# A change to a kernel

A Trainium2 kernel in raw Bass. Each change is traced through the code before it is run; then its result is given, and at the end why.

## The inputs

From the reference program:

~~~python
kernel_name = 'mk_xattn_ffn_d1_seqx_r8_a7a450'
~~~

The reference program's inputs, by name, type and shape:

~~~text
x: float32 [16, 128, 256]
ctx_1024: float32 [16, 128, 128]
L0_xattn_Wq: float32 [256, 2048]
L0_xattn_Wk: float32 [128, 2048]
L0_xattn_Wv: float32 [128, 2048]
L0_xattn_Wo: float32 [2048, 256]
L0_xattn_gq: float32 [128]
L0_xattn_gk: float32 [128]
L0_ffn_w_gate: float32 [1024, 256]
L0_ffn_w_up: float32 [1024, 256]
L0_ffn_w_down: float32 [256, 1024]
L0_ffn_ln_weight: float32 [1024]
~~~

## The kernel

This version passes the check below. Parts that the changes do not touch are left out, as marked.

~~~python
from contextlib import ExitStack
import concourse.bass as bass
from concourse import mybir
from concourse.alu_op_type import AluOpType as ALU
F32 = mybir.dt.float32
F16 = mybir.dt.float16
ACT = mybir.ActivationFunctionType
AX_X = mybir.AxisListType.X
ABSMAX = bass.bass_isa.ReduceOp.absmax
RADD = bass.bass_isa.ReduceOp.add
P = 128
B, SQ, DM = 16, 128, 256
SKV, CD = 128, 128
H, D = 16, 128
INNER = H * D
FF = 1024
KT = DM // P
G, HG = 4, 4
GW = HG * D
NT = B * G
FJ = FF // P
ATT_EPS = 1e-5
LN_EPS = 1e-5
# ... lines 24 to 31 left out
K_SCALE = 256.0
P_SCALE = 32768.0
# ... lines 34 to 39 stand in the diff
    with stack:
        def sb(name, shape, dt=F32):
            return stack.enter_context(nc.sbuf_tensor(name, shape, dt))
        def pb(name, shape, dt=F32):
            return stack.enter_context(nc.psum_tensor(name, shape, dt))
        def sem(name):
            return stack.enter_context(nc.semaphore(name))
        xs = sb("xs", [P, B, DM])
# ... lines 48 to 51 left out
        cs = sb("cs", [P, 2, B, CD], F16)
        As = sb("As", [P, 2, H, DM], F16)
        stage = sb("stage", [P, 6144])
        wq_f = stage[:, 0:KT * INNER].rearrange("p (k n) -> p k n", k=KT)
        wk_f = stage[:, KT * INNER:6144]
        raw = sb("raw", [P, 4096])
        cT_f = raw[:, 0:B * SKV]
        c_f = raw[:, B * SKV:4096].rearrange("p (b n) -> p b n", b=B)
        A_raw = sb("A_raw", [P, H * DM])
        A_f = A_raw[:, :].rearrange("p (h n) -> p h n", h=H)
        wvo = sb("wvo", [P, 6144])
        wvT_f = wvo[:, 0:H * CD].rearrange("p (h c) -> p h c", h=H)
        wo_f = wvo[:, H * CD:6144].rearrange("p (h n) -> p h n", h=H)
        ident = sb("ident", [P, P], F16)
        ones = sb("ones", [P, 2], F16)
        gqk = sb("gqk", [P, 2])
        st6 = sb("st6", [P, B, 6])
        mv = sb("mv", [P, B, 2])
# ... lines 70 to 78 stand in the diff
        gcol = sb("gcol", [P, 1])
        epsq = sb("epsq", [P, 1])
# ... lines 81 to 95 left out
        rq = sb("rq", [P, 4, HG])
        smax = sb("smax", [P, 2, HG])
        nbias = sb("nbias", [P, 2, HG])
        pe = wvo[:, 3 * 2 * GW:4 * 2 * GW].rearrange("p (s n) -> p s n", s=2)
        psm = sb("psm", [P, 2, HG])
        rinv = sb("rinv", [P, 2, HG])
# ... lines 102 to 109 stand in the diff
        KB, QB = KQ[:, 0:GW], KQ[:, GW:2 * GW]
        SB, OB = SO[:, 0:GW], SO[:, GW:2 * GW]
        TK = pb("TK", [P, 2 * GW], F16)
# ... lines 113 to 118 stand in the diff
        cT_in = sem("cT_in")
        c_in = sem("c_in")
        wvo_in = sem("wvo_in")
# ... lines 122 to 128 left out
        amax_ok = sem("amax_ok")
        gmax_ok = sem("gmax_ok")
        scales_ok = sem("scales_ok")
        h_ok = sem("h_ok")
        hhi_ok = sem("hhi_ok")
        hlo_ok = sem("hlo_ok")
        hT_ps = sem("hT_ps")
# ... lines 136 to 143 stand in the diff
        A_hi = sem("A_hi")
        A_lo = sem("A_lo")
# ... lines 146 to 149 left out
        kn_ok = sem("kn_ok")
# ... lines 151 to 153 left out
        kT_ok = sem("kT_ok")
        q_ps = sem("q_ps")
        qhi_ok = sem("qhi_ok")
        qlo_ok = sem("qlo_ok")
# ... lines 158 to 161 left out
        rq_ok = sem("rq_ok")
        s_ps = sem("s_ps")
        smax_ok = sem("smax_ok")
        nb_ok = sem("nb_ok")
        exp_ok = sem("exp_ok")
# ... lines 167 to 171 left out
        pT_ok = sem("pT_ok")
        o_ps = sem("o_ps")
        ohi_ok = sem("ohi_ok")
        olo_ok = sem("olo_ok")
        e_ps = sem("e_ps")
        x1_ok = sem("x1_ok")
        absum = sb("absum", [P, 3])
# ... lines 179 to 192 left out
        fvar = sb("fvar", [P, B])
# ... lines 194 to 206 left out
        wsum_ok = sem("wsum_ok")
# ... lines 208 to 210 left out
        wc_ok = sem("wc_ok")
        lnr_in = sem("lnr_in")
        f_st = sem("f_st")
        f_va = sem("f_va")
        f_rs = sem("f_rs")
# ... lines 216 to 238 left out
        f_hT = sem("f_hT")
        f_y = sem("f_y")
# ... lines 241 to 255 stand in the diff
            return G * b + g if isinstance(b, int) else -1
        def batch(b, g, off):
            return b + (g - off) // G
        def need(eng, s, b, g, off, back=0):
            k = g - off + 1 - back
            if isinstance(b, int):
                if G * b + k > 0:
                    eng.wait_ge(s, G * b + k)
            else:
                eng.wait_ge(s, b * G + k)
        def pairs(matmul, out, left, right, start, stop):
            for n, (i, j) in enumerate(((0, 0), (0, 1), (1, 0))):
                last = matmul(out, lhsT=left(i), rhs=right(j), start=start and n == 0, stop=stop and n == 2)
            return last
        def heads(ap):
            return ap.rearrange("p (h n) -> p h n", h=HG)
# ... lines 272 to 275 left out
        def group_cols(g):
            return slice(g * GW, (g + 1) * GW)
        splits = [(lambda i: cTs[:, i, 0:512], cT_f[:, 0:512], 1)]
        for g in range(G):
# ... lines 280 to 288 stand in the diff
                sp.dma_start(xs[:, 4 * i:4 * i + 4, :],
                             x[4 * i:4 * i + 4].rearrange("b p n -> p b n")).then_inc(x_in[i], 16)
            sp.dma_start(wk_f, wk).then_inc(wk_in, 16)
            sp.dma_start(wvT_f, wvT.rearrange("(h d) c -> d h c", d=D)).then_inc(wvo_in, 16)
            sp.dma_start(wo_f, wo.rearrange("(h d) n -> d h n", d=D)).then_inc(wvo_in, 16)
            sp.dma_start(c_f, ctx.rearrange("b p n -> p b n")).then_inc(c_in, 16)
            sp.wait_ge(w_lo, W_SPLIT)
# ... lines 296 to 302 stand in the diff
                sp.dma_start(out[t], fo[:, t % 2, :]).then_inc(stored[t % 2], 16)
            for i in range(2):
                sp.wait_ge(stored[i], 16 * B // 2)
        @block.gpsimd
        def _(pool):
            pool.memset(ident[:, :], 0.0).then_inc(pchain, 1)
            pool.memset(negh[:, :], -0.5).then_inc(consts, 1)
# ... lines 310 to 312 left out
            pool.affine_select(out=ident[:, :], in_=ident[:, :], compare_op=ALU.not_equal, fill=1.0,
                               base=0, pattern=[[-1, P]], channel_multiplier=1).then_inc(consts, 1)
# ... lines 315 to 322 stand in the diff
                    need(pool, qse_ok, b, g, 2)
# ... lines 324 to 335 stand in the diff
                    need(pool, pT_ps, b, g, 4, 2)
                    pool.tensor_tensor(phl[:, s, 1, :], pn[:, s, :], phl[:, s, 0, :],
                                       ALU.subtract).then_inc(plo_ok, 1)
                if live(b, g, 0):
                    s = g % 2
                    need(pool, kse_ok, b, g, 0)
# ... lines 342 to 359 stand in the diff
                    need(pool, f_hr, b, g, 3, 2)
                    pool.tensor_tensor(hw[:, s, :], hh[:, s, :], lnr, ALU.mult).then_inc(f_hw, 1)
                    need(pool, f_va2, b, g, 3)
# ... lines 363 to 369 stand in the diff
            act.dma_start(gqk[:, 0:1], gq).then_inc(g_in, 16)
            act.dma_start(gqk[:, 1:2], gk).then_inc(g_in, 16)
            act.dma_start(wq_f, wq.rearrange("(k p) n -> p k n", p=P)).then_inc(wq_in, 16)
            def copy_scaled(o, i, s):
# ... lines 374 to 382 stand in the diff
                act.copy(hT[:, :, :, b * SQ:(b + 1) * SQ],
# ... lines 384 to 409 stand in the diff
                    need(act, s_ps, b, g, 0, 4)
                    copy_scaled(qhl[:, g, 0, :], QB, gcol[:, 0:1])
                    need(act, qslo_ok, b, g, 0, 2)
# ... lines 413 to 418 stand in the diff
                        c = slice(h * D, (h + 1) * D)
                        ins = act.activation(kjunk[:, s, c], KB[:, c], ACT.Square, accum_out=kss[:, s, h:h + 1])
                    ins.then_inc(ksq_ok, 1)
                if live(b, g, AT_O):
                    s = (g - AT_O) % 2
                    need(act, o_ps, b, g, AT_O)
                    need(act, e_ps, b, g, AT_O, 2)
                    act.activation(ohl[:, s, 0, :], OB, ACT.Copy, scale=O_SHIFT).then_inc(ohi_ok, 1)
                if live(b, g, 1):
                    s = (g - 1) % 2
                    need(act, kn_ok, b, g, 1)
                    need(act, kT_ps, b, g, 1, 2)
                    act.copy(khl[:, s, 0, :], kn[:, s, :]).then_inc(khi_ok, 1)
                if live(b, g, AT_S):
                    s = (g - AT_S) % 2
                    need(act, nb_ok, b, g, AT_S)
                    need(act, pn_ok, b, g, AT_S, 2)
                    for h in range(HG):
                        c = slice(h * SKV, (h + 1) * SKV)
                        ins = act.activation(pe[:, s, c], SB[:, c], ACT.Exp,
# ... lines 439 to 451 stand in the diff
                    need(act, f_hh, b, g, 3)
                    need(act, f_va2, b, g, 3, 4)
                    act.activation(hjunk[:, s, :], hh[:, s, :], ACT.Square,
                                   accum_out=hss[:, r, :]).then_inc(f_sq, 1)
                if live(b, g, AT_GU, B):
                    r = (g - AT_GU) % SLOTS
                    need(act, f_gu, b, g, AT_GU)
                    need(act, f_hh, b, g, AT_GU, 1)
                    act.activation(sil, KQ[:, :], ACT.Silu, scale=xcg[:, r, 0:1]).then_inc(f_sil, 1)
                if live(b, g, 4, B):
                    s, r = (g - 4) % 2, (g - 4) % SLOTS
                    need(act, f_s2, b, g, 4)
                    need(act, f_hq, b, g, 4, 2)
                    act.activation(hr[:, s, :], hw[:, s, :], ACT.Identity, scale=hfa[:, r, :],
                                   bias=roundc[:, 0:1]).then_inc(f_hr, 1)
                if live(b, g, AT_HT, B):
                    s = (g - AT_HT) % 2
                    need(act, f_hT_ps, b, g, AT_HT)
                    need(act, f_y, b, g, AT_HT, 2)
                    act.copy(hqT[:, s, :, :], TP[:, :].rearrange("p (j n) -> p j n", j=FJ)).then_inc(f_hT, 1)
                if live(b, g, 0, B):
                    s, r = g % 2, g % SLOTS
                    need(act, f_sx, b, g, 0)
# ... lines 475 to 481 stand in the diff
            def link(ins):
                count[0] += 1
                ins.then_inc(chain, 1)
                dve.wait_ge(chain, count[0])
            for i in range(4):
                dve.wait_ge(x_in[i], 16)
                for b in range(4 * i, 4 * i + 4):
                    ins = dve.bn_stats(st6[:, b, :], xs[:, b, :])
            link(ins)
            for b in range(B):
                ins = dve.bn_aggr(mv[:, b, :], st6[:, b, :])
            link(ins)
            dve.tensor_scalar(rstd[:, :], mv[:, :, 1], LN_EPS, None, ALU.add).then_inc(stats, 1)
            dve.wait_ge(g_in, 32)
            link(dve.tensor_tensor(gg[:, :], gqk[:, 0:1], gqk[:, 1:2], ALU.mult))
            dve.tensor_reduce(amax[:, 3:4], gg[:, :], axis=AX_X, op=ALU.max, apply_absolute_value=True)
            dve.wait_ge(cT_in, 16)
# ... lines 499 to 521 stand in the diff
            link(dve.tensor_scalar(scl[:, :], tmp[:, 4:8], TOP, None, ALU.mult))
            link(dve.tensor_scalar(epsk[:, :], scl[:, 1:2], scl[:, 2:3], None, ALU.mult))
            dve.tensor_scalar(epsq[:, :], scl[:, 0:1], scl[:, 0:1], Q_EPS * 2.0 ** -19, ALU.mult, ALU.mult)
# ... lines 525 to 530 stand in the diff
                    dst, src, n = splits[i]
                    dve.wait_ge(w_hi, i + 1)
# ... lines 533 to 559 stand in the diff
                    dve.reciprocal(rinv[:, s, :], psm[:, s, :]).then_inc(rinv_ok, 1)
                if live(b, g, 5):
# ... lines 562 to 564 left out
                    dve.tensor_copy(pT[:, s, :, :], TP[:, :].rearrange("p (a n) -> p a n", a=2)).then_inc(pT_ok, 1)
                if live(b, g, 4):
                    s = (g - 4) % 2
                    need(dve, rinv_ok, b, g, 4)
                    need(dve, plo_ok, b, g, 4, 2)
# ... lines 570 to 575 stand in the diff
                if live(b, g, 0):
                    s = g % 2
                    need(dve, qsq_ok, b, g, 0)
# ... lines 579 to 588 stand in the diff
                    dve.scalar_tensor_tensor(out=ohl[:, s, 1, :], in0=OB, scalar=O_SHIFT,
                                             in1=ohl[:, s, 0, :], op0=ALU.mult,
                                             op1=ALU.subtract).then_inc(olo_ok, 1)
                if live(b, g, AT_TK):
                    s = (g - AT_TK) % 2
# ... lines 594 to 608 stand in the diff
                    need(dve, klo_ok, b, g, 0, 2)
                    dve.tensor_tensor(heads(kn[:, s, :]), heads(KB), spread(rk[:, s, :], D),
                                      ALU.mult).then_inc(kn_ok, 1)
                if live(b, g, AT_SSQ):
# ... lines 613 to 615 left out
                    dve.tensor_scalar(qse[:, s, :], MB[:, 0:HG], epsq[:, 0:1], mulq[:, 0:1],
                                      ALU.add, ALU.mult).then_inc(qse_ok, 1)
                if (g - AT_E) % G == G - 1 and live(b, g, AT_E):
                    bb = batch(b, g, AT_E)
                    need(dve, e_ps, b, g, AT_E)
                    dve.scalar_tensor_tensor(out=xs[:, bb, :], in0=EB[:, 0:DM], scalar=osc[:, 0:1],
                                             in1=xs[:, bb, :], op0=ALU.mult, op1=ALU.add).then_inc(x1_ok, 1)
                if (g - AT_E - 1) % G == G - 1 and live(b, g, AT_E + 1):
# ... lines 624 to 652 stand in the diff
                    dve.tensor_reduce(ham[:, r, :], hw[:, s, :], axis=AX_X, op=ALU.max,
                                      apply_absolute_value=True).then_inc(f_hm, 1)
                if live(b, g, 1, B):
# ... lines 656 to 658 left out
                    dve.tensor_scalar(fxq[:, s, :], fxr[:, s, :], -ROUND, None, ALU.add).then_inc(f_xq, 1)
                if live(b, g, 4, B):
# ... lines 661 to 663 left out
                    dve.tensor_scalar(hcl[:, r, :], ham[:, r, :], hrr[:, r, :], 1e-5,
                                      ALU.mult, ALU.max).then_inc(f_hc, 1)
# ... lines 666 to 707 left out
                if live(b, g, 0, B):
# ... lines 709 to 712 left out
                    dve.tensor_scalar(xsc[:, r, :], xin[:, r, :], 127.0, None, ALU.mult).then_inc(f_sx, 1)
                if live(b, g, AT_GU, B):
# ... lines 715 to 718 left out
                    dve.scalar_tensor_tensor(out=hh[:, s, :], in0=SO[:, :], scalar=xcg[:, r, 1:2], in1=sil,
                                             op0=ALU.mult, op1=ALU.mult).then_inc(f_hh, 1)
                if live(b, g, AT_T, B):
# ... lines 722 to 724 left out
                    dve.tensor_copy(fxT[:, s, :, :],
                                    TK[:, 0:2 * P].rearrange("p (k n) -> p k n", k=KT)).then_inc(f_xT, 1)
                if live(b, g, 4, B):
                    s = (g - 4) % 2
# ... lines 729 to 737 stand in the diff
                if b >= 2:
                    te.wait_ge(hT_ok, b - 1)
                bank = (TK, TP)[b % 2]
# ... lines 741 to 759 stand in the diff
                        te.wait_ge(w_lo, 3 + 2 * g)
                    if now(b, g) == G:
                        te.wait_ge(w_lo, CT_SPLIT)
                    tok = bass.ds(b * SKV, SKV)
                    need(te, qlo_ok, b, g, 0, 1)
                    for h in range(HG):
                        c = slice((g * HG + h) * D, (g * HG + h + 1) * D)
                        for k in range(KT):
# ... lines 768 to 781 stand in the diff
                        ins = pairs(te.matmul, EB[:, 0:DM],
                                    lambda i: ohl[:, s, i, h * SQ:(h + 1) * SQ],
                                    lambda j: As[:, j, gi * HG + h, :],
                                    gi == 0 and h == 0, gi == G - 1 and h == HG - 1)
                    ins.then_inc(e_ps, 1)
# ... lines 787 to 793 stand in the diff
                          True, True).then_inc(o_ps, 1)
                if live(b, g, AT_TK):
# ... lines 796 to 798 left out
                    for a in range(2):
                        for h in range(HG):
                            c = a * GW + h * P
                            ins = te.transpose(TK[:, c:c + P], khl[:, s, a, h * P:(h + 1) * P], ident[:, :])
                    ins.then_inc(kT_ps, 1)
# ... lines 804 to 813 left out
                if live(b, g, AT_TP):
# ... lines 815 to 817 left out
                    for a in range(2):
                        for h in range(HG):
                            c = a * GW + h * P
                            ins = te.transpose(TP[:, c:c + P], phl[:, s, a, h * P:(h + 1) * P], ident[:, :])
                    ins.then_inc(pT_ps, 1)
                if live(b, g, AT_SSQ):
# ... lines 824 to 826 left out
                    for h in range(HG):
                        for a in range(2):
# ... lines 829 to 837 stand in the diff
                    need(te, f_hh, b, g, AT_GU, 1)
                    for banks, w in ((KQ, wgq), (SO, wuq)):
                        for i in range(2):
                            for k in range(KT):
                                ins = te.matmul(banks[:, i * 512:(i + 1) * 512], lhsT=fxT[:, s, k, :],
                                                rhs=w[:, k, i * 512:(i + 1) * 512],
                                                start=k == 0, stop=k == KT - 1)
                    ins.then_inc(f_gu, 1)
                if live(b, g, AT_HT, B):
                    s = (g - AT_HT) % 2
                    need(te, f_hq, b, g, AT_HT)
                    need(te, f_hT, b, g, AT_HT, 1)
                    for j in range(FJ):
                        ins = te.transpose(TP[:, j * P:(j + 1) * P], hq[:, s, j * P:(j + 1) * P], ident[:, :])
                    ins.then_inc(f_hT_ps, 1)
                if live(b, g, AT_T, B):
                    s = (g - AT_T) % 2
                    need(te, f_xq, b, g, AT_T)
                    need(te, f_xT, b, g, AT_T, 1)
                    for k in range(KT):
                        ins = te.transpose(TK[:, k * P:(k + 1) * P], fxq[:, s, k * P:(k + 1) * P], ident[:, :])
                    ins.then_inc(f_xT_ps, 1)
                if live(b, g, AT_DN, B):
                    s = (g - AT_DN) % 2
                    need(te, f_hT, b, g, AT_DN)
                    need(te, f_out, b, g, AT_DN, 1)
                    for j in range(FJ):
# ... lines 865 to 871 stand in the diff
    import numpy as np
# ... lines 873 to 892 left out
    args = [nc.dram_tensor(k, v.shape, mybir.dt.from_np(v.dtype), kind="ExternalInput").ap()
            for k, v in arrays.items()]
    args.append(nc.dram_tensor("out_0", _OUT, F32, kind="ExternalOutput").ap())
# ... lines 896 to 898 left out
~~~

## The check

Each version is built for the chip and then run in the instruction-level simulator with its race detector on. The run must end, and the outputs must be finite and agree with the reference within bounds. A version can fail by a data race, a semaphore race, a deadlock, NaN or inf, wrong values, a read of memory that it has not written, or a refusal by the build. The simulator fills memory that was never written with NaN and refuses most reads of bytes that still belong to an earlier tile.

## Change 1, to the kernel above

~~~diff
--- before.py
+++ after.py
@@ -34,6 +34,11 @@
 O_SHIFT = 2.0 ** -12
 AT_SSQ, AT_TK, AT_S, AT_TP, AT_O, AT_E = 1, 2, 3, 4, 5, 6
 AT_T, AT_GU, AT_HT, AT_DN = 1, 2, 5, 6
+FFN_AT = NT + AT_O - AT_GU
+PREP_AT = NT - G
+LN_SLOTS = 4
+WVO_AT = 12
+W_CHUNKS = 12
 SLOTS = 4
 def build_program(nc, x, ctx, ctxT, wq, wk, wvT, wo, gq, gk, wgT, wuT, wdT, lnw, out):
     stack = ExitStack()
@@ -70,9 +75,11 @@
         rstd = sb("rstd", [P, B])
         negh = sb("negh", [P, 16])
         amax = sb("amax", [P, 4])
+        wmax = sb("wmax", [P, W_CHUNKS])
         gmax = sb("gmax", [P, 4])
         scl = sb("scl", [P, 4])
-        amaxA = sb("amaxA", [P, 1])
+        amaxA = sb("amaxA", [P, 4])
+        gmaxA4 = sb("gmaxA4", [P, 4])
         gmaxA = sb("gmaxA", [P, 1])
         sclA = sb("sclA", [P, 1])
         gg = sb("gg", [P, 1])
@@ -102,8 +109,9 @@
         pn = wvo[:, 4 * 2 * GW:5 * 2 * GW].rearrange("p (s n) -> p s n", s=2)
         phl = sb("phl", [P, 2, 2, GW], F16)
         pT = sb("pT", [P, 2, 2, GW], F16)
-        hf = phl[:, 0, :, :].rearrange("p a n -> p (a n)").bitcast(F32).rearrange("p (s n) -> p s n", s=2)
-        hs = phl[:, 1, :, :].rearrange("p s (a n) -> p s a n", a=2)
+        hf = A_raw[:, 0:LN_SLOTS * DM].rearrange("p (s n) -> p s n", s=LN_SLOTS)
+        hs = A_raw[:, LN_SLOTS * DM:2 * LN_SLOTS * DM].bitcast(F16).rearrange(
+            "p (s a n) -> p s a n", s=LN_SLOTS, a=2)
         ohl = sb("ohl", [P, 2, 2, GW], F16)
         KQ = pb("KQ", [P, 2 * GW])
         SO = pb("SO", [P, 2 * GW])
@@ -113,6 +121,7 @@
         TP = pb("TP", [P, 2 * GW], F16)
         EB = pb("EB", [P, 512])
         MB = pb("MB", [P, 512])
+        A_banks = (SB, OB, EB[:, :], MB[:, :], KB, QB)
         x_in = [sem(f"x_in{i}") for i in range(4)]
         wq_in = sem("wq_in")
         wk_in = sem("wk_in")
@@ -136,8 +145,10 @@
         hT_ok = sem("hT_ok")
         w_hi = sem("w_hi")
         w_lo = sem("w_lo")
+        c_hi = sem("c_hi")
+        c_lo = sem("c_lo")
         A_ps = sem("A_ps")
-        A_cp = sem("A_cp")
+        A_cp = [sem(f"A_cp{i}") for i in range(2)]
         Amax_ok = sem("Amax_ok")
         AgM_ok = sem("AgM_ok")
         Ascl_ok = sem("Ascl_ok")
@@ -241,15 +252,23 @@
         f_out = sem("f_out")
         stored = [sem(f"stored{i}") for i in range(2)]
         block = stack.enter_context(nc.Block())
-        def steps(eng, step, n, last):
-            for b in (0, 1):
+        def straight(step, lo, hi):
+            for s in range(lo, hi):
+                step(s // G, s % G)
+        def steps(eng, step, ffn):
+            straight(step, 0, 2 * G)
+            with eng.Fori(2, B - 1) as b:
                 for g in range(G):
                     step(b, g)
-            with eng.Fori(2, n) as b:
+            straight(step, NT - G, FFN_AT)
+            for s in range(G):
+                step((FFN_AT + s) // G, (FFN_AT + s) % G)
+                ffn(0, s)
+            straight(ffn, G, 2 * G)
+            with eng.Fori(2, B // G) as b:
                 for g in range(G):
-                    step(b, g)
-            for s in range(n * G, n * G + last + 1):
-                step(s // G, s % G)
+                    ffn(b, g)
+            straight(ffn, B, B + AT_DN)
         def live(b, g, off, n=NT):
             return not isinstance(b, int) or 0 <= G * b + g - off < n
         def now(b, g):
@@ -280,9 +299,9 @@
             splits.append((part("k", group_cols(g)), wk_f[:, group_cols(g)], 2))
             splits.append((part("q", group_cols(g)), wq_f[:, :, group_cols(g)], 0))
         splits.append((lambda i: cTs[:, i, 512:B * SKV], cT_f[:, 512:B * SKV], 1))
-        splits.append((lambda i: cs[:, i, :, :], c_f[:, :, :], 1))
-        SPLIT_AT = {-1: (0, 3), 0: (3, 5), 1: (5, 7), 2: (7, 9), 3: (9, 10), 4: (10, 11)}
-        W_SPLIT, CT_SPLIT, C_SPLIT = 9, 10, 11
+        SPLIT_AT = {-1: (0, 3), 0: (3, 5), 1: (5, 7), 2: (7, 9), 3: (9, 10)}
+        W_SPLIT, CT_SPLIT = 9, 10
+        ln_parts = (slice(0, B - 1), slice(B - 1, B))
         @block.sync
         def _(sp):
             for i in range(4):
@@ -296,7 +315,8 @@
             for c, n, w in ((0, KT, wgT), (2048, KT, wuT), (4096, FJ, wdT)):
                 sp.dma_start(stage[:, c:c + 2048].rearrange("p (k n) -> p k n", k=n),
                              w.rearrange("(k p) n -> p k n", p=P)).then_inc(ffn_in, 16)
-            sp.wait_ge(w_lo, C_SPLIT)
+            sp.wait_ge(w_lo, CT_SPLIT)
+            sp.wait_ge(c_lo, 1)
             sp.dma_start(lnr, lnw.to_broadcast([P, FF])).then_inc(lnr_in, 16)
             for t in range(B):
                 sp.wait_ge(f_out, t + 1)
@@ -315,8 +335,18 @@
             pool.wait_ge(consts, 4)
             pool.wait_ge(stats, 1)
             pool.tensor_tensor(rstd[:, :], rstd[:, :], negh[:, 0:B], ALU.pow).then_inc(rstd_ok, 1)
+            for b in range(B):
+                pool.wait_ge(hhi_ok, b + 1)
+                s = b % LN_SLOTS
+                pool.tensor_tensor(hs[:, s, 1, :], hf[:, s, :], hs[:, s, 0, :], ALU.subtract).then_inc(hlo_ok, 1)
             pool.wait_ge(amax_ok, 1)
             pool.partition_all_reduce(gmax[:, :], amax[:, :], P, ABSMAX).then_inc(gmax_ok, 1)
+            pool.wait_ge(scales_ok, 1)
+            pool.wait_ge(c_in, 16)
+            pool.tensor_scalar(cs[:, 0, :, :], c_f, scl[:, 1:2], None, ALU.mult).then_inc(c_hi, 1)
+            pool.wait_ge(c_hi, 1)
+            pool.scalar_tensor_tensor(out=cs[:, 1, :, :], in0=c_f, scalar=scl[:, 1:2], in1=cs[:, 0, :, :],
+                                      op0=ALU.mult, op1=ALU.subtract).then_inc(c_lo, 1)
             def step(b, g):
                 if live(b, g, 2):
                     s = (g - 2) % 2
@@ -324,12 +354,14 @@
                     need(pool, exp_ok, b, g, 2, 4)
                     pool.tensor_tensor(rq[:, (g - 2) % 4, :], qse[:, s, :], negh[:, 0:HG],
                                        ALU.pow).then_inc(rq_ok, 1)
+                if live(b, g, 2):
+                    s = (g - 2) % 2
                     need(pool, khi_ok, b, g, 2)
                     pool.tensor_tensor(khl[:, s, 1, :], kn[:, s, :], khl[:, s, 0, :],
                                        ALU.subtract).then_inc(klo_ok, 1)
                 if now(b, g) == 2:
-                    pool.wait_ge(Amax_ok, 1)
-                    pool.partition_all_reduce(gmaxA[:, :], amaxA[:, :], P, ABSMAX).then_inc(AgM_ok, 1)
+                    pool.wait_ge(Amax_ok, 2)
+                    pool.partition_all_reduce(gmaxA4[:, :], amaxA[:, :], P, ABSMAX).then_inc(AgM_ok, 1)
                 if live(b, g, 4):
                     s = (g - 4) % 2
                     need(pool, phi_ok, b, g, 4)
@@ -342,18 +374,23 @@
                     need(pool, kn_ok, b, g, 0, 2)
                     pool.tensor_tensor(rk[:, s, :], kse[:, s, :], negh[:, 0:HG],
                                        ALU.pow).then_inc(rk_ok, 1)
+                if live(b, g, 0):
+                    s = g % 2
                     need(pool, qsq_ok, b, g, 0)
                     need(pool, ssq_ps, b, g, 0, 2)
                     pool.tensor_tensor(qshl[:, s, 1, :], qsq[:, s, :], qshl[:, s, 0, :],
                                        ALU.subtract).then_inc(qslo_ok, 1)
-                if now(b, g) == NT:
-                    pool.wait_ge(wsum_ok, 1)
+                if now(b, g) == PREP_AT:
+                    pool.wait_ge(wsum_ok, 3)
                     pool.partition_all_reduce(gsum[:, :], absum[:, :], P, RADD).then_inc(wgs_ok, 1)
-            steps(pool, step, B, AT_E)
-            pool.wait_ge(f_va, 1)
-            pool.tensor_tensor(fvar[:, :], fvar[:, :], negh[:, 0:B], ALU.pow).then_inc(f_rs, 1)
-            pool.wait_ge(lnr_in, 16)
             def ffn(b, g):
+                for i, c in enumerate(ln_parts):
+                    if now(b, g) == i * G:
+                        pool.wait_ge(f_va, i + 1)
+                        pool.tensor_tensor(fvar[:, c], fvar[:, c], negh[:, c], ALU.pow).then_inc(f_rs, 1)
+                if now(b, g) == 3:
+                    pool.wait_ge(lnr_in, 16)
+                    pool.wait_ge(wc_ok, 6)
                 if live(b, g, 3, B):
                     s, r = (g - 3) % 2, (g - 3) % SLOTS
                     need(pool, f_hh, b, g, 3)
@@ -363,7 +400,7 @@
                     need(pool, f_s2, b, g, 3, 4)
                     pool.tensor_tensor(hrr[:, r, :], hva[:, r, :], negh[:, 0:1],
                                        ALU.pow).then_inc(f_rr, 1)
-            steps(pool, ffn, B // G, AT_DN)
+            steps(pool, step, ffn)
         @block.scalar
         def _(act):
             act.dma_start(cT_f, ctxT).then_inc(cT_in, 16)
@@ -374,9 +411,9 @@
                 return act.activation(o, i, ACT.Copy, scale=s)
             def h_high(b):
                 act.wait_ge(h_ok, b + 1)
-                if b >= 2:
-                    act.wait_ge(hT_ps, b - 1)
-                act.copy(hs[:, b % 2, 0, :], hf[:, b % 2, :]).then_inc(hhi_ok, 1)
+                if b >= LN_SLOTS:
+                    act.wait_ge(hT_ps, b - LN_SLOTS + 1)
+                act.copy(hs[:, b % LN_SLOTS, 0, :], hf[:, b % LN_SLOTS, :]).then_inc(hhi_ok, 1)
             def h_out(b):
                 act.wait_ge(hT_ps, b + 1)
                 bank = (TK, TP)[b % 2]
@@ -384,26 +421,29 @@
                          bank[:, 0:512].rearrange("p (a k n) -> p a k n", a=2, k=KT)).then_inc(hT_ok, 1)
             for b in range(B):
                 h_high(b)
-                if b >= 1:
-                    h_out(b - 1)
+                if b >= 2:
+                    h_out(b - 2)
+            h_out(B - 2)
             h_out(B - 1)
-            for i in range(H // 2):
-                act.wait_ge(A_ps, i + 1)
-                bank = (KB, QB, SB, OB)[i % 4]
-                act.copy(A_f[:, 2 * i:2 * i + 2, :],
-                         bank.rearrange("p (h n) -> p h n", h=2)).then_inc(A_cp, 1)
+            def wvo_out(lo, hi):
+                for i in range(lo, hi, 2):
+                    act.wait_ge(A_ps, i + 1)
+                    act.copy(A_f[:, 2 * i:2 * i + 2, :],
+                             A_banks[i % 6].rearrange("p (h n) -> p h n", h=2)).then_inc(A_cp[0], 1)
+            wvo_out(0, 4)
             act.wait_ge(scales_ok, 1)
             def split(at):
                 for dst, src, n in splits[slice(*SPLIT_AT.get(at, (0, 0)))]:
-                    if at == 4:
-                        act.wait_ge(c_in, 16)
                     copy_scaled(dst(0), src, scl[:, n:n + 1]).then_inc(w_hi, 1)
             split(-1)
+            wvo_out(4, 8)
             def step(b, g):
-                split(now(b, g) if now(b, g) in range(5) else None)
-                if now(b, g) == 4:
+                if now(b, g) in SPLIT_AT:
+                    split(now(b, g))
+                if now(b, g) in range(4, 8):
                     act.wait_ge(Ascl_ok, 1)
-                    copy_scaled(As[:, 0, :, :], A_f, sclA[:, 0:1]).then_inc(A_hi, 1)
+                    hg = slice(g * HG, (g + 1) * HG)
+                    copy_scaled(As[:, 0, hg, :], A_f[:, hg, :], sclA[:, 0:1]).then_inc(A_hi, 1)
                 if live(b, g, 0):
                     s = g % 2
                     need(act, q_ps, b, g, 0)
@@ -413,6 +453,8 @@
                     act.activation(qsq[:, s, :], QB, ACT.Square, scale=SQ_SHIFT)
                     need(act, ssq_ps, b, g, 0, 2)
                     act.activation(qshl[:, s, 0, :], QB, ACT.Square, scale=SQ_SHIFT).then_inc(qsq_ok, 1)
+                if live(b, g, 0):
+                    s = g % 2
                     need(act, k_ps, b, g, 0)
                     need(act, kse_ok, b, g, 0, 2)
                     for h in range(HG):
@@ -439,13 +481,12 @@
                                              scale=rq[:, (g - AT_S) % 4, h:h + 1],
                                              bias=nbias[:, s, h:h + 1], accum_out=psm[:, s, h:h + 1])
                     ins.then_inc(exp_ok, 1)
-                if NT <= now(b, g) < NT + 6:
-                    i = G * b + g - NT
+                if PREP_AT < now(b, g) <= PREP_AT + 6:
+                    i = G * b + g - PREP_AT - 1
                     c = slice(i * 1024, (i + 1) * 1024)
                     act.wait_ge(wscl_ok, 1)
                     act.activation(stage[:, c], stage[:, c], ACT.Identity, scale=winv[:, i // 2:i // 2 + 1],
                                    bias=roundc[:, 0:1]).then_inc(wr_ok, 1)
-            steps(act, step, B, AT_E)
             def ffn(b, g):
                 if live(b, g, 3, B):
                     s, r = (g - 3) % 2, (g - 3) % SLOTS
@@ -475,7 +516,7 @@
                     need(act, f_xq, b, g, 0, 2)
                     act.activation(fxr[:, s, :], fx[:, s, :], ACT.Identity, scale=xsc[:, r, :],
                                    bias=roundc[:, 0:1]).then_inc(f_xr, 1)
-            steps(act, ffn, B // G, AT_DN)
+            steps(act, step, ffn)
         @block.vector
         def _(dve):
             count = [0]
@@ -499,23 +540,24 @@
             dve.tensor_reduce(amax[:, 1:2], cT_f, axis=AX_X, op=ALU.max, apply_absolute_value=True)
             dve.wait_ge(rstd_ok, 1)
             link(dve.tensor_scalar(rstd[:, :], rstd[:, :], H_SCALE, None, ALU.mult))
-            def h_low(b):
-                dve.wait_ge(hhi_ok, b + 1)
-                dve.tensor_tensor(hs[:, b % 2, 1, :], hf[:, b % 2, :], hs[:, b % 2, 0, :],
-                                  ALU.subtract).then_inc(hlo_ok, 1)
             for b in range(B):
-                if b >= 2:
-                    h_low(b - 2)
-                    dve.wait_ge(hlo_ok, b - 1)
-                dve.tensor_scalar(hf[:, b % 2, :], xs[:, b, :], mv[:, b, 0:1], rstd[:, b:b + 1],
+                if b >= LN_SLOTS:
+                    dve.wait_ge(hlo_ok, b - LN_SLOTS + 1)
+                dve.tensor_scalar(hf[:, b % LN_SLOTS, :], xs[:, b, :], mv[:, b, 0:1], rstd[:, b:b + 1],
                                   ALU.subtract, ALU.mult).then_inc(h_ok, 1)
-            h_low(B - 2)
-            h_low(B - 1)
-            dve.wait_ge(wk_in, 16)
-            dve.tensor_reduce(amax[:, 2:3], wk_f, axis=AX_X, op=ALU.max, apply_absolute_value=True)
-            dve.wait_ge(wq_in, 16)
-            dve.tensor_reduce(amax[:, 0:1], stage[:, 0:KT * INNER], axis=AX_X, op=ALU.max,
-                              apply_absolute_value=True).then_inc(amax_ok, 1)
+                i = b - (B - W_CHUNKS)
+                if i >= 0:
+                    n = (8 + i) % W_CHUNKS
+                    dve.wait_ge(*((wk_in, 16) if n >= 8 else (wq_in, 16)))
+                    ins = dve.tensor_reduce(wmax[:, n:n + 1], stage[:, n * 512:(n + 1) * 512], axis=AX_X,
+                                            op=ALU.max, apply_absolute_value=True)
+            link(ins)
+            dve.tensor_reduce(amax[:, 0:1], wmax[:, 0:8], axis=AX_X, op=ALU.max)
+            dve.tensor_reduce(amax[:, 2:3], wmax[:, 8:12], axis=AX_X, op=ALU.max).then_inc(amax_ok, 1)
+            def wvo_out(i):
+                dve.wait_ge(A_ps, i + 1)
+                dve.tensor_copy(A_f[:, 2 * i:2 * i + 2, :],
+                                A_banks[i % 6].rearrange("p (h n) -> p h n", h=2)).then_inc(A_cp[1], 1)
             dve.wait_ge(gmax_ok, 1)
             link(dve.tensor_scalar(tmp[:, 0:4], gmax[:, :], TINY, None, ALU.max))
             link(dve.reciprocal(tmp[:, 4:8], tmp[:, 0:4]))
@@ -525,6 +567,9 @@
             dve.tensor_scalar(mulq[:, :], tmp[:, 7:8], tmp[:, 7:8], 2.0 ** 32, ALU.mult, ALU.mult)
             link(dve.tensor_scalar(epsk[:, :], epsk[:, :], epsk[:, :], D * Q_EPS, ALU.mult, ALU.mult))
             dve.tensor_scalar(gcol[:, :], gg[:, :], tmp[:, 7:8], Q_SHIFT, ALU.mult, ALU.mult).then_inc(scales_ok, 1)
+            dve.wait_ge(hT_ps, B)
+            for i in range(1, 5, 2):
+                wvo_out(i)
             def split(at):
                 lo, hi = SPLIT_AT.get(at, (0, 0))
                 for i in range(lo, hi):
@@ -533,27 +578,32 @@
                     dve.scalar_tensor_tensor(out=dst(1), in0=src, scalar=scl[:, n:n + 1], in1=dst(0),
                                              op0=ALU.mult, op1=ALU.subtract).then_inc(w_lo, 1)
             split(-1)
-            def setup(s):
-                split(s)
-                if s == 1:
-                    dve.wait_ge(A_cp, H // 2)
-                    dve.tensor_reduce(amaxA[:, :], A_raw[:, :], axis=AX_X, op=ALU.max,
-                                      apply_absolute_value=True).then_inc(Amax_ok, 1)
-                if s == 3:
+            for i in range(5, 8, 2):
+                wvo_out(i)
+            def step(b, g):
+                if now(b, g) in SPLIT_AT:
+                    split(now(b, g))
+                if now(b, g) in (1, 2):
+                    dve.wait_ge(A_cp[0], H // 4)
+                    dve.wait_ge(A_cp[1], H // 4)
+                    for n in (2 * g - 2, 2 * g - 1):
+                        ins = dve.tensor_reduce(amaxA[:, n:n + 1], A_raw[:, n * 1024:(n + 1) * 1024], axis=AX_X,
+                                                op=ALU.max, apply_absolute_value=True)
+                    ins.then_inc(Amax_ok, 1)
+                if now(b, g) == 3:
                     dve.wait_ge(AgM_ok, 1)
+                    link(dve.tensor_reduce(gmaxA[:, :], gmaxA4[:, :], axis=AX_X, op=ALU.max))
                     link(dve.tensor_scalar(gmaxA[:, :], gmaxA[:, :], TINY, None, ALU.max))
                     link(dve.reciprocal(sclA[:, :], gmaxA[:, :]))
                     link(dve.tensor_scalar(sclA[:, :], sclA[:, :], TOP, None, ALU.mult))
                     link(dve.tensor_scalar(osc[:, :], scl[:, 1:2], sclA[:, :], P_SCALE * O_SHIFT,
                                            ALU.mult, ALU.mult))
                     dve.reciprocal(osc[:, :], osc[:, :]).then_inc(Ascl_ok, 1)
-                if s == 5:
-                    dve.wait_ge(A_hi, 1)
-                    dve.scalar_tensor_tensor(out=As[:, 1, :, :], in0=A_f, scalar=sclA[:, 0:1],
-                                             in1=As[:, 0, :, :], op0=ALU.mult, op1=ALU.subtract).then_inc(A_lo, 1)
-            def step(b, g):
-                if now(b, g) in range(6):
-                    setup(now(b, g))
+                if now(b, g) in range(4, 8):
+                    dve.wait_ge(A_hi, g + 1)
+                    hg = slice(g * HG, (g + 1) * HG)
+                    dve.scalar_tensor_tensor(out=As[:, 1, hg, :], in0=A_f[:, hg, :], scalar=sclA[:, 0:1],
+                                             in1=As[:, 0, hg, :], op0=ALU.mult, op1=ALU.subtract).then_inc(A_lo, 1)
                 if live(b, g, 4):
                     s = (g - 4) % 2
                     need(dve, exp_ok, b, g, 4)
@@ -570,6 +620,8 @@
                     dve.scalar_tensor_tensor(out=heads(pn[:, s, :]), in0=heads(pe[:, s, :]), scalar=P_SCALE,
                                              in1=spread(rinv[:, s, :], SKV), op0=ALU.mult,
                                              op1=ALU.mult).then_inc(pn_ok, 1)
+                if live(b, g, 4):
+                    s = (g - 4) % 2
                     need(dve, pn_ok, b, g, 4)
                     need(dve, pT_ps, b, g, 4, 2)
                     dve.tensor_copy(phl[:, s, 0, :], pn[:, s, :]).then_inc(phi_ok, 1)
@@ -579,10 +631,23 @@
                     dve.scalar_tensor_tensor(out=qhl[:, g, 1, :], in0=QB, scalar=gcol[:, 0:1],
                                              in1=qhl[:, g, 0, :], op0=ALU.mult,
                                              op1=ALU.subtract).then_inc(qlo_ok, 1)
+                if live(b, g, AT_S):
+                    s, r = (g - AT_S) % 2, (g - AT_S) % 4
+                    need(dve, s_ps, b, g, AT_S)
+                    dve.tensor_reduce(smax[:, s, :], heads(SB), axis=AX_X, op=ALU.max).then_inc(smax_ok, 1)
+                if live(b, g, 0):
+                    s = g % 2
                     need(dve, ksq_ok, b, g, 0)
                     need(dve, rk_ok, b, g, 0, 2)
                     dve.tensor_scalar(kse[:, s, :], kss[:, s, :], epsk[:, 0:1], 2.0 ** -23,
                                       ALU.add, ALU.mult).then_inc(kse_ok, 1)
+                if live(b, g, AT_S):
+                    s, r = (g - AT_S) % 2, (g - AT_S) % 4
+                    need(dve, smax_ok, b, g, AT_S)
+                    need(dve, rq_ok, b, g, AT_S)
+                    need(dve, exp_ok, b, g, AT_S, 2)
+                    dve.scalar_tensor_tensor(out=nbias[:, s, :], in0=smax[:, s, :], scalar=-1.0,
+                                             in1=rq[:, r, :], op0=ALU.mult, op1=ALU.mult).then_inc(nb_ok, 1)
                 if live(b, g, AT_O):
                     s = (g - AT_O) % 2
                     need(dve, ohi_ok, b, g, AT_O)
@@ -594,15 +659,6 @@
                     need(dve, kT_ps, b, g, AT_TK)
                     need(dve, s_ps, b, g, AT_TK, 2)
                     dve.tensor_copy(kT[:, s, :, :], TK[:, :].rearrange("p (a n) -> p a n", a=2)).then_inc(kT_ok, 1)
-                if live(b, g, AT_S):
-                    s, r = (g - AT_S) % 2, (g - AT_S) % 4
-                    need(dve, s_ps, b, g, AT_S)
-                    dve.tensor_reduce(smax[:, s, :], heads(SB), axis=AX_X, op=ALU.max).then_inc(smax_ok, 1)
-                    need(dve, smax_ok, b, g, AT_S)
-                    need(dve, rq_ok, b, g, AT_S)
-                    need(dve, exp_ok, b, g, AT_S, 2)
-                    dve.scalar_tensor_tensor(out=nbias[:, s, :], in0=smax[:, s, :], scalar=-1.0,
-                                             in1=rq[:, r, :], op0=ALU.mult, op1=ALU.mult).then_inc(nb_ok, 1)
                 if live(b, g, 0):
                     s = g % 2
                     need(dve, rk_ok, b, g, 0)
@@ -624,29 +680,33 @@
                     bb = batch(b, g, AT_E + 1)
                     dve.wait_ge(x1_ok, bb + 1)
                     dve.bn_stats(st6[:, bb, :], xs[:, bb, :]).then_inc(f_st, 1)
-                i = now(b, g) - NT
-                if i == 0:
+                if now(b, g) in (5, 6, 7):
+                    n = now(b, g) - 5
                     dve.wait_ge(ffn_in, 48)
-                    for n in range(3):
-                        ins = dve.tensor_reduce(absum[:, n:n + 1], stage[:, n * 2048:(n + 1) * 2048], axis=AX_X,
-                                                op=ALU.add, apply_absolute_value=True)
-                    ins.then_inc(wsum_ok, 1)
+                    dve.tensor_reduce(absum[:, n:n + 1], stage[:, n * 2048:(n + 1) * 2048], axis=AX_X,
+                                      op=ALU.add, apply_absolute_value=True).then_inc(wsum_ok, 1)
+                if now(b, g) == PREP_AT:
                     dve.wait_ge(wgs_ok, 1)
                     link(dve.tensor_scalar(wmean[:, :], gsum[:, :], 1.0 / (DM * FF), 1e-5, ALU.mult, ALU.max))
                     dve.reciprocal(winv[:, :], wmean[:, :]).then_inc(wscl_ok, 1)
-                if 0 <= i < 6:
+                if PREP_AT + 2 <= now(b, g) < PREP_AT + 8:
+                    i = now(b, g) - PREP_AT - 2
                     c = slice(i * 1024, (i + 1) * 1024)
                     dve.wait_ge(wr_ok, i + 1)
                     link(dve.tensor_scalar(stage[:, c], stage[:, c], -ROUND, -1.0, ALU.add, ALU.max))
                     dve.tensor_scalar(tern[:, c], stage[:, c], 1.0, None, ALU.min).then_inc(wc_ok, 1)
-            steps(dve, step, B, AT_E + 1)
-            dve.wait_ge(f_st, B)
-            for b in range(B):
-                ins = dve.bn_aggr(mv[:, b, :], st6[:, b, :])
-            link(ins)
-            dve.tensor_scalar(fvar[:, :], mv[:, :, 1], LN_EPS, None, ALU.add).then_inc(f_va, 1)
-            dve.wait_ge(f_rs, 1)
             def ffn(b, g):
+                for i, c in enumerate(ln_parts):
+                    if now(b, g) == i * G:
+                        dve.wait_ge(f_st, c.stop)
+                        for t in range(c.start, c.stop):
+                            ins = dve.bn_aggr(mv[:, t, :], st6[:, t, :])
+                        link(ins)
+                        dve.tensor_scalar(fvar[:, c], mv[:, c, 1], LN_EPS, None, ALU.add).then_inc(f_va, 1)
+                    if now(b, g) == i * (2 * G - 1):
+                        dve.wait_ge(f_rs, i + 1)
+                if now(b, g) == 0:
+                    dve.wait_ge(q_ps, NT)
                 if live(b, g, 4, B):
                     s, r = (g - 4) % 2, (g - 4) % SLOTS
                     need(dve, f_hw, b, g, 4)
@@ -729,9 +789,16 @@
                     need(dve, f_hr, b, g, 4)
                     need(dve, f_hT_ps, b, g, 4, 2)
                     dve.tensor_scalar(hq[:, s, :], hr[:, s, :], -ROUND, None, ALU.add).then_inc(f_hq, 1)
-            steps(dve, ffn, B // G, AT_DN)
+            steps(dve, step, ffn)
         @block.tensor
         def _(te):
+            def wvo_product(i):
+                if i >= 6:
+                    te.wait_ge(A_cp[i % 2], (i - 6) // 2 + 1)
+                for j in range(2):
+                    ins = te.matmul(A_banks[i % 6][:, j * DM:(j + 1) * DM], lhsT=wvT_f[:, 2 * i + j, :],
+                                    rhs=wo_f[:, 2 * i + j, :], start=True, stop=True)
+                ins.then_inc(A_ps, 1)
             te.wait_ge(consts, 4)
             for b in range(B):
                 te.wait_ge(hlo_ok, b + 1)
@@ -741,19 +808,17 @@
                 for a in range(2):
                     for k in range(KT):
                         c = (a * KT + k) * P
-                        ins = te.transpose(bank[:, c:c + P], hs[:, b % 2, a, k * P:(k + 1) * P], ident[:, :])
+                        ins = te.transpose(bank[:, c:c + P], hs[:, b % LN_SLOTS, a, k * P:(k + 1) * P], ident[:, :])
                 ins.then_inc(hT_ps, 1)
-            te.wait_ge(wvo_in, 32)
-            for i in range(H // 2):
-                if i >= 4:
-                    te.wait_ge(A_cp, i - 3)
-                bank = (KB, QB, SB, OB)[i % 4]
-                for j in range(2):
-                    ins = te.matmul(bank[:, j * DM:(j + 1) * DM], lhsT=wvT_f[:, 2 * i + j, :],
-                                    rhs=wo_f[:, 2 * i + j, :], start=True, stop=True)
-                ins.then_inc(A_ps, 1)
+                if b == WVO_AT:
+                    te.wait_ge(wvo_in, 32)
+                if WVO_AT <= b < WVO_AT + 6:
+                    wvo_product(b - WVO_AT)
+            for i in range(B - WVO_AT, H // 2):
+                wvo_product(i)
             te.wait_ge(hT_ok, B)
-            te.wait_ge(A_cp, H // 2)
+            for s in A_cp:
+                te.wait_ge(s, H // 4)
             def step(b, g):
                 if live(b, g, 0):
                     if now(b, g) in range(G):
@@ -768,14 +833,18 @@
                             ins = pairs(te.matmul, QB[:, h * SQ:(h + 1) * SQ], lambda i: wqs[:, i, k, c],
                                         lambda j: hT[:, j, k, tok], k == 0, k == KT - 1)
                     ins.then_inc(q_ps, 1)
+                if live(b, g, 0):
+                    tok = bass.ds(b * SKV, SKV)
                     need(te, kn_ok, b, g, 0, 1)
                     pairs(te.matmul, KB, lambda i: cTs[:, i, tok],
                           lambda j: wks[:, j, g * GW:(g + 1) * GW], True, True).then_inc(k_ps, 1)
                 if live(b, g, AT_E):
                     gi, s = (g - AT_E) % G, (g - AT_E) % 2
-                    if now(b, g) == AT_E:
-                        te.wait_ge(A_lo, 1)
-                    elif gi == 0:
+                    if now(b, g) in (AT_E, AT_E + 1):
+                        te.wait_ge(A_lo, now(b, g) - AT_E + 1)
+                    if now(b, g) == 2 * G:
+                        te.wait_ge(A_lo, G)
+                    if now(b, g) != AT_E and gi == 0:
                         te.wait_ge(x1_ok, batch(b, g, AT_E))
                     need(te, olo_ok, b, g, AT_E)
                     for h in range(HG):
@@ -787,7 +856,7 @@
                 if live(b, g, AT_O):
                     s, bb = (g - AT_O) % 2, batch(b, g, AT_O)
                     if now(b, g) == AT_O:
-                        te.wait_ge(w_lo, C_SPLIT)
+                        te.wait_ge(c_lo, 1)
                     need(te, pT_ok, b, g, AT_O)
                     need(te, olo_ok, b, g, AT_O, 1)
                     pairs(te.matmul, OB, lambda i: cs[:, i, bb, :], lambda j: pT[:, s, j, :],
@@ -829,9 +898,17 @@
                             ins = te.matmul(MB[:, h:h + 1], lhsT=qshl[:, s, a, h * P:(h + 1) * P],
                                             rhs=ones[:, 0:1], start=a == 0, stop=a == 1)
                     ins.then_inc(ssq_ps, 1)
-            steps(te, step, B, AT_E)
-            te.wait_ge(wc_ok, 6)
             def ffn(b, g):
+                if now(b, g) == AT_T:
+                    te.wait_ge(kT_ok, NT)
+                if now(b, g) == AT_GU:
+                    te.wait_ge(wc_ok, 6)
+                    for s in (kn_ok, qlo_ok, exp_ok, olo_ok):
+                        te.wait_ge(s, NT)
+                if now(b, g) == AT_HT:
+                    te.wait_ge(pT_ok, NT)
+                if now(b, g) == AT_DN:
+                    te.wait_ge(x1_ok, B)
                 if live(b, g, AT_GU, B):
                     s = (g - AT_GU) % 2
                     need(te, f_xT, b, g, AT_GU)
@@ -865,7 +942,7 @@
                         ins = te.matmul(EB[:, 0:DM], lhsT=hqT[:, s, j, :], rhs=wdq[:, j, :],
                                         start=j == 0, stop=j == FJ - 1)
                     ins.then_inc(f_y, 1)
-            steps(te, ffn, B // G, AT_DN)
+            steps(te, step, ffn)
 _OUT = (B, SQ, DM)
 def kernel(x, ctx_1024, L0_xattn_Wq, L0_xattn_Wk, L0_xattn_Wv, L0_xattn_Wo, L0_xattn_gq, L0_xattn_gk,
            L0_ffn_w_gate, L0_ffn_w_up, L0_ffn_w_down, L0_ffn_ln_weight):
~~~

### Trace

1. Hunks in order.
 - New constants: `FFN_AT` = 64+5-2 = 67, `PREP_AT` = 60, `LN_SLOTS`, `WVO_AT`, `W_CHUNKS`.
 - Buffers: `wmax`, `amaxA` [P,4], `gmaxA4`. `hf` and `hs` move from `phl` to `A_raw`.
 - `A_banks` names SB, OB, EB, MB, KB, QB. Semaphores `c_hi` and `c_lo` are new, and `A_cp` becomes two.
 - `steps` is rewritten: attention and FFN share one schedule, with Fori(2, 15) and Fori(2, 4).
 - `splits` loses the context entry. `SPLIT_AT` keeps key -1. `ln_parts` is new.
 - SP adds a wait on `c_lo`.
 - Pool gets the low LN halves, `cs`, a four-column all-reduce and the moved FFN waits.
 - ACT: LN with four slots, `wvo_out`, new split dispatch, `As` in four parts, moved weight rounding.
 - DVE: weight maxima in chunks, odd `wvo_out`, new split dispatch, `As` low parts, reordered step blocks, LN statistics in two parts.
 - PE: `wvo_product` interleaved with the transposes, `A_lo` counts, waits at the start of the FFN.

2. `hf`/`hs` sizes. `hf` covers A_raw columns 0:1024 as 4x256 fp32. `hs` covers 1024:2048, which is 2048 fp16 elements = 4x2x256. Both fit.
 For b=4, DVE waits `hlo_ok` >= 1 before rewriting slot 0, and ACT waits `hT_ps` >= 1. For b=15 these are 12 and 12. Pool waits `hhi_ok` b+1, which follows ACT's wait on `h_ok`. Slot reuse is ordered.

3. Can the A copies overwrite live `hf`/`hs` bytes? Copy 0 writes columns 0:512, copy 1 writes 512:1024, copy 2 writes 1024:1536, copy 3 writes 1536:2048. ACT passes `h_out(B - 1)`, which waits `hT_ps` >= 16. DVE has `dve.wait_ge(hT_ps, B)`. PE raised that count only after `hlo_ok` 16, so Pool's reads are finished too. Ordered.

4. `A_banks`. Products 0..5 take six banks, and 6 and 7 reuse SB and OB. `te.wait_ge(A_cp[i % 2], (i - 6) // 2 + 1)` gives `A_cp[0]` >= 1 for product 6 and `A_cp[1]` >= 1 for product 7. ACT copies 0,2,4,6 and DVE 1,3,5,7, so each semaphore reaches 4 = H//4. The final PE waits match. Could this hang? ACT copies 0 and 2 before `scales_ok`, DVE copies 1 and 3 after it, and neither needs products 6 or 7 by then. No cycle.

5. `cs` on Pool waits `scales_ok` and `c_in`. The low part waits `c_hi`, and PE waits `c_lo` >= 1 at step 5. Both operands are SBUF, so GpSimd may take them. The maxima use columns 8..11 first (`wk_in`), then 0..7 (`wq_in`), and `link(ins)` precedes the two final reductions.

6. The schedule. `straight(step, 0, 8)` covers 0..7, the loop covers 8..59, then 60..66, then 67..70 beside `ffn(0, 0..3)`. The last e_ps is step 69 and the last `bn_stats` step 70, so the end is covered. FFN runs 4..7, a loop over 8..15, then 16..21, and 21-6 = 15 is the last down product. Counts close.

7. Split dispatch. The printed body of `now` is `return G * b + g if isinstance(b, int) else -1`. Inside `with eng.Fori(2, B - 1) as b`, b is no Python int, so `now` is -1 at each of the four g.
 Before the change, ACT called `split(now(b, g) if now(b, g) in range(5) else None)` and DVE guarded with `in range(6)`, so -1 selected nothing. The new line on both engines is `if now(b, g) in SPLIT_AT:` and `SPLIT_AT = {-1: (0, 3), 0: (3, 5), ...}`. Is -1 meant only for the prologue call `split(-1)`? The membership test is on the dict's keys, and -1 is one of them. So the test is true at every loop step.

8. What the loop body then holds. On ACT each g emits three `copy_scaled` calls for splits 0, 1 and 2: the high parts of cTs[:, 0, 0:512], of wks group 0 and of wqs group 0. They carry no wait at all in front of them, only `then_inc(w_hi, 1)`. Thirteen trips times four steps give 52 repeats, 156 extra increments. On DVE each g emits `dve.wait_ge(w_hi, i + 1)` for i = 0, 1, 2, so 1, 2 and 3, then reads `dst(0)` and writes `dst(1)`.

9. Does any wait order these rewrites? `w_hi` is already 10 after step 3, so DVE's waits for 1..3 are met at once. At b=2, g=0 ACT writes the high half of cTs columns 0:512 while DVE reads that same half. Nothing orders that pair.
 PE at b=2 reads `cTs[:, i, tok]` with tok = 256:384 for `KB`, within columns 0:512, and `wks[:, j, 0:GW]`, plus `wqs[:, i, k, c]` for the group-0 heads. PE's w_lo waits sit under `now(b, g) in range(G)` or `now(b, g) == G`, so the loop has none. ACT's rewrite of wqs group 0 comes at the head of its step, before its `need(act, q_ps, ...)`, so PE's q matmuls of step 8 may be reading it. Different engines run independently, as the Trainium skill's architecture page says: unsynced access to the same memory is a hazard. Is there a backward edge instead? Before these reads PE's step 8 waits only `qlo_ok` and `kn_ok` of step 7, and both follow DVE work issued before DVE's step-8 split, so DVE's new writes stay unordered with PE's reads.

10. The values are also lost. SP loads FFN weights into `stage` columns 0:6144 after `w_lo` >= 9, and `wq_f` and `wk_f` are views of those bytes. A split in the loop would scale FFN weights into wqs and wks group 0. That is a second consequence, visible only in the outputs.

11. Remaining places, briefly. The A maxima take 2+2 columns and `Amax_ok` reaches 2 before Pool's wait. `A_hi` rises to 4 with g+1 waits, and PE waits `A_lo` 1, 2 and then 4. `wsum_ok` reaches 3 at steps 5..7. `wr_ok` i+1 at step 62+i follows ACT's step 61+i, and `PREP_AT` comparisons exclude -1. The FFN `ln_parts` take f_st 15 at ffn step 0: the stats of batch 14 come at step 66, before 67. The tail waits (`kT_ok`, `pT_ok`, `x1_ok`) match their final counts.

12. Weighing. The repeated `split(-1)` is certain, since it follows from the dict key and the value of `now`. The first trip of the attention loop already holds unordered ACT writes against DVE and PE accesses to cTs, wqs and wks. The race detector meets these before the wrong outputs could be compared. No earlier hang or build fault emerged. The forecast is a data race on the split operands in the loop.

Verdict before the run: it fails with a data race (chance of passing: 3 in 100).

### Result

The version was refused by the build.

~~~text
ValueError: I-152: Engine Pool is invalid for TensorScalarPtr instruction. Must be DVE. A scalar_tensor_tensor runs only on the Vector engine (DVE), and the compiler refuses the program. Use nc.vector.scalar_tensor_tensor
  line 973, in kernel: build_program(nc, *args)
  line 326, in build_program: @block.gpsimd
  line 348, in _: pool.scalar_tensor_tensor(out=cs[:, 1, :, :], in0=c_f, scalar=scl[:, 1:2], in1=cs[:, 0, :, :],
~~~

## Trying a fix

The message rejects `scalar_tensor_tensor` issued on Pool, at line 348: only DVE may run it. The change moved the context split from ACT and DVE to Pool, so its low part became `pool.scalar_tensor_tensor`. The preceding `pool.tensor_scalar`, with the same pointer scalar, raised nothing there. Pool needs a multiply, a completed wait and a separate subtract. `c_f` can hold the scaled fp32 values, since its printed readers are only these instructions and `lnr` waits for `c_lo`; this keeps the work on Pool. No other printed Pool line uses the rejected operation. Steps 7 to 9 also hold: `SPLIT_AT` has key -1, which `now` returns inside `Fori`. That separate fault would show after the build, so both guards must admit only 0 to 3.

~~~diff
--- before.py
+++ after.py
@@ -346,6 +346,7 @@
             pool.tensor_scalar(cs[:, 0, :, :], c_f, scl[:, 1:2], None, ALU.mult).then_inc(c_hi, 1)
             pool.wait_ge(c_hi, 1)
-            pool.scalar_tensor_tensor(out=cs[:, 1, :, :], in0=c_f, scalar=scl[:, 1:2], in1=cs[:, 0, :, :],
-                                      op0=ALU.mult, op1=ALU.subtract).then_inc(c_lo, 1)
+            pool.tensor_scalar(c_f, c_f, scl[:, 1:2], None, ALU.mult).then_inc(c_hi, 1)
+            pool.wait_ge(c_hi, 2)
+            pool.tensor_tensor(cs[:, 1, :, :], c_f, cs[:, 0, :, :], ALU.subtract).then_inc(c_lo, 1)
             def step(b, g):
                 if live(b, g, 2):
@@ -439,5 +440,5 @@
             wvo_out(4, 8)
             def step(b, g):
-                if now(b, g) in SPLIT_AT:
+                if now(b, g) in range(4):
                     split(now(b, g))
                 if now(b, g) in range(4, 8):
@@ -582,5 +583,5 @@
                 wvo_out(i)
             def step(b, g):
-                if now(b, g) in SPLIT_AT:
+                if now(b, g) in range(4):
                     split(now(b, g))
                 if now(b, g) in (1, 2):
~~~

The patched Pool code uses operation forms that occur elsewhere on Pool. `c_hi` rises to 1 and then 2, and each wait separates dependent accesses to `c_f` and `cs`. The in-place multiply yields the same fp32 product, and no buffer is added. The split guards reject -1, so all ten splits run once. Remaining risks are a left-out reader or alias of `raw`, and overlaps in the merged attention and FFN schedule that rest on left-out views. Passing is more likely than not. Chance of passing: 77 in 100.

The patched version passed the check.

The run confirms that the refusal is gone and that all three hunks pass together; it was not made on a chip. The guard hunks were not tested alone, so the race is not proven by a run. The patch cures the refusal and keeps the split on Pool; it gives up the unscaled `c_f`. Issuing the low half from DVE was another place. The forecast's "operation forms that occur elsewhere on Pool" is false for `tensor_scalar`: the printed code has it on Pool only for this split. That `lnr` shares bytes with `raw` rests on left-out lines.

## Why change 1 failed

`scalar_tensor_tensor` is an instruction of DVE alone. The rule comes from the build's own message and is independent of shapes, memory and order. Before the change the same arithmetic was the last entry of `splits`: ACT made the high half and DVE made the low half, each on an engine that has its instruction.

The loop fault is separate, and no run showed it by itself. A prologue key must not be reachable from a step whose number is unknown. The earlier guards, `in range(5)` and `in range(6)`, kept the loop's -1 out.

On a chip. The build refuses this version, so no program exists and nothing reaches a chip.

The trace in hindsight. Step 5 went wrong: "Both operands are SBUF, so GpSimd may take them." It checked the memory and not whether Pool has the instruction. In the printed code every other `scalar_tensor_tensor` is issued by `dve`; the other elementwise Pool arithmetic printed is `tensor_tensor` and, new in this change, one `tensor_scalar`. That should have raised the question, though only the build's rule settles it.

The fault of steps 7 to 9 stands in the code and was not run, because the build stopped first. The patched version does not have it. Step 8's count of 52 repeats and 156 increments is right. Step 12 ranked this fault first, but a build refusal precedes any race.

Step 11 is wrong that PE waits `A_lo` 1, 2 and then 4. The third wait stands under `now(b, g) == 2 * G`, and step 8 is the first step inside `Fori`, where `now` is -1, so that wait is never emitted. The patched version leaves it so. PE's `olo_ok` waits at steps 8 and 9 still order these reads, because DVE raises counts 3 and 4 after it writes the third and fourth parts of `As`.

To carry over. When a change moves an instruction to another engine, check that this engine accepts that instruction as well as its memory: `scalar_tensor_tensor` on Pool is refused at build. Also, a membership test on a dict matches its sentinel key, here -1, which `now` returns inside a loop.
